# A change to a kernel

A Trainium2 kernel in raw Bass. Each change is traced through the code before it is run; then its result is given, and at the end why.

## The inputs

The reference program's inputs, by name, type and shape:

~~~text
L0_attn_x: float32 [4, 2048, 256]
L0_attn_qkv_w: float32 [256, 768]
L0_attn_qkv_b: float32 [768]
L0_attn_out_w: float32 [256, 256]
L0_attn_out_b: float32 [256]
L0_ffn_gate_w: float32 [16, 256]
L0_ffn_gate_bias: float32 [16]
L0_ffn_w1: float32 [16, 192, 256]
L0_ffn_w2: float32 [16, 256, 192]
L0_ffn_w3: float32 [16, 192, 256]
L0_ffn_ws1: float32 [192, 256]
L0_ffn_ws2: float32 [256, 192]
L0_ffn_ws3: float32 [192, 256]
L0_c: float32 [4, 256]
L0_wmod: float32 [256, 1536]
~~~

## The kernel

This version passes the check below. Parts that the changes do not touch are left out, as marked.

~~~python
from contextlib import ExitStack
import numpy as np
import concourse.bass as bass
from concourse import mybir
F32 = mybir.dt.float32
I32 = mybir.dt.int32
U32 = mybir.dt.uint32
BF16 = mybir.dt.bfloat16
ALU = mybir.AluOpType
ACT = mybir.ActivationFunctionType
AX = mybir.AxisListType
B, T, D, H, HD = 4, 2048, 256, 16, 16
N = B * T
NT = N // 128
E, I, G = 16, 192, 4
IH = I // 2
NE = E + 1
TOPK = 4
PARTS = 2
FIRST = (0, 32)
TILES = (32, 32)
MT = max(TILES)
NI = tuple(n * TOPK + E - 1 for n in TILES)
BIG = 1e30
EPS = 1e-5
XT, PT_, NP, XI, XS, YG, RB, XQ, YO = 3, 3, 5, 5, 6, 3, 8, 6, 3
OWN = 5
STEPS = [(c, kt) for c in range(4) for kt in range(4 * c + 4)]
W_PARTS = ((0, 3), (3, 6), (6, 9), (9, 12), (12, 15), (15, NE))
ROUTE_SLOTS = 167
LOADS = [(z, 64 * odd + row, odd, k, n) for odd in (0, 1)
         for z, row, k, n in ((0, 0, 0, 2), (0, 32, 0, 2), (1, 0, 0, 1), (1, 16, 0, 1), (1, 32, 1, 1), (1, 48, 1, 1))]
LOADS += [(z, 64 - 64 * odd + row, odd, k, 1) for odd in (0, 1) for z, row, k in ((0, 0, 2), (0, 16, 0), (1, 0, 0), (1, 16, 2))]
NL = len(LOADS)
class Arena:
    def __init__(self, nc, at, end=None):
        self.nc, self.at, self.end = nc, at, end
    def __call__(self, name, shape, dt):
        size = (int(np.prod(shape[1:])) * (2 if dt == BF16 else 4) + 31) // 32 * 32
        assert self.end is None or self.at + size <= self.end, name
        t = self.nc.alloc_sbuf_tensor_at(name, shape, dt, offset=self.at)
        self.at += size
        return t
class Sems(dict):
    def __init__(self, nc, ctx):
        self.nc, self.ctx = nc, ctx
    def __missing__(self, name):
        self[name] = self.ctx.enter_context(self.nc.semaphore(name))
        return self[name]
class Once:
    def __init__(self, eng):
        self.eng, self.seen = eng, {}
    def wait_ge(self, sem, value):
        if self.seen.get(sem.num, 0) < value:
            self.eng.wait_ge(sem, value)
            self.seen[sem.num] = value
class Order:
    def __init__(self):
        self.items, self.nth = [], {}
    def __call__(self, name, *at):
        seen = self.nth.setdefault(name, {})
        seen[at] = len(seen) + 1
        self.items.append((name, *at))
    def n(self, name, *at):
        return self.nth[name][at]
    def has(self, name, *at):
        return at in self.nth.get(name, {})
class Units:
    def __init__(self):
        self.count, self.names, self.bank, self.before = 0, [], {}, {}
        self.banks = [1, 7]
    def __call__(self, *item):
        n = len(self.banks)
        self.bank[item] = self.banks[self.count % n]
        self.before[item] = self.names[self.count - n] if self.count >= n else None
        self.names.append(item)
        self.count += 1
def max_items(g):
    for p in (0, 1):
        for t in range(16):
            for kc in range(t // 4 + 1):
                for j in (2 * p, 2 * p + 1):
                    yield ("max", g, j, t, kc)
def plan():
# ... lines 85 to 87 left out
    def unit(name, *at):
        if name in ("max", "nturn", "o_proj", "o_turn", "o_logits", "cnt"):
            u(name, *at)
        o(name, *at)
# ... lines 92 to 103 left out
    def maximum(item):
        unit(*item)
        g, j, t, kc = item[1:]
        if (j % 2, t, kc) == (1, 15, 3):
            o("neg", g, j // 2)
            turns.append([3, ("nturn", g, j // 2)])
        else:
            for x in list(turns):
                x[0] -= 1
                if x[0] == 0:
                    turns.remove(x)
                    unit(*x[1])
# ... lines 116 to 132 left out
    def fill(c):
        nonlocal filled
        if c >= 8:
            filled += 1
            while len(early) > total - total * filled // 96:
                maximum(early.pop(0))
# ... lines 139 to 169 left out
    u.banks = [4, 5, 6]
    late = []
    def tick():
        for x in list(late):
            x[0] -= 1
            if x[0] <= 0:
                late.remove(x)
                for item in x[1]:
                    o(*item)
    def project(b):
        stages = ("o_load", "o_proj", "o_x1", "o_stat", "o_h2", "o_turn", "o_logits")
        for it in range(16 + len(stages) - 1):
            for d in reversed(range(len(stages))):
                if 0 <= it - d < 16:
                    while stages[d] == "o_proj" and not o.has("on", b, 3, (it - d) // 4):
                        yield
                    unit(stages[d], b, it - d)
                    yield
    def route(p):
        o("route0", p)
        while not o.has("o_logits", (FIRST[p] + TILES[p] - 1) // 16, 15):
            yield
        o("sge", p)
        for k in range(ROUTE_SLOTS):
            if k in (81, 82):
                unit("cnt", p, k - 81)
            o("route", p, k)
            yield
# ... lines 198 to 211 left out
    def chain(*gens):
        for f in gens:
            yield from f
    def drain(f):
        for _ in f:
            pass
    def pumped(pumps):
        for x in pumps:
            x[1] += x[2]
            while x[1] >= 1:
                x[1] -= 1
                next(x[0], None)
    pend = []
    def values(g, i):
        c, kt = STEPS[i]
        o("pv", g, i)
        if kt == 4 * c + 3:
            o("oc", g // 4, g % 4, c)
            late.append([6, [("inv", g // 4, g % 4, c)]])
            late.append([10, [("on", g // 4, g % 4, c)]])
# ... lines 232 to 237 left out
    def maxima(upto):
        nonlocal done
        while done < upto:
            maximum(mu[done])
            done += 1
    def flat_turns():
        while turns:
            unit(*turns.pop(0)[1])
# ... lines 246 to 263 left out
        at = done
# ... lines 265 to 302 left out
    while pend:
        values(*pend.pop(0))
    o("w2")
    u.banks = [7]
    o("experts")
    def collect(p):
        o("yg", p, 0)
        o("yg", p, 1)
        for t in range(TILES[p]):
            if t + 2 < TILES[p]:
                o("yg", p, t + 2)
            yield
            while p > 0 and not o.has("fin", t):
                yield
            for j in range(TOPK):
                if j:
                    yield
                o("comb", p, t, j)
    jobs = [("x", 0, i) for i in range(NI[0])]
    jobs += [("x", 1, i) for i in range(NI[1])]
    jobs += [("s", i // 32, i) for i in range(NT)]
    def run(n0, n1, *pumps):
        pumps = [[f, 0.0, rate] for f, rate in pumps]
        for n in range(n0, min(n0 + XQ - 1, n1)):
            if not o.has("jload", n):
                o("jload", n)
        for m in range(n0, n1 + 3):
            for n in range(max(n0, m - 3), min(m, n1 - 1) + 1):
                if m - n == 0:
                    o("jin", n)
                    if jobs[n][0] == "s":
                        o("xload", n)
                    if n + XQ - 1 < n1:
                        o("jload", n + XQ - 1)
                elif m - n == 1:
                    o("jgate", n)
                elif m - n == 2:
                    o("jturn", n)
                else:
                    o("jdown", n)
                    if jobs[n][0] == "s":
                        o("fin", jobs[n][2])
            tick()
            pumped(pumps)
        for f in pumps:
            drain(f[0])
    def once(name, *at):
        while not o.has(name, *at):
            yield
# ... lines 352 to 356 left out
def program(nc, x, wqk, wv, bqk, bv, wo, ob, gw, gbias, w13, w2, cT, wmod, ropec, ropes, consts, fconst, out):
    def scratch(name, shape, dt=F32):
        return nc.dram_tensor(name, shape, dt, kind="Internal").ap()
# ... lines 360 to 367 left out
    o, u, jobs = plan()
    with ExitStack() as ctx:
        s = Sems(nc, ctx)
        PB = ctx.enter_context(nc.psum_tensor("PB", [128, 8, 512], F32))
        A = Arena(nc, (int(nc.sbuf_base) + 31) // 32 * 32)
        ident = A("ident", [128, 128], F32)
# ... lines 374 to 379 left out
        mx = A("mx", [128, 4, 16, 4], F32)
# ... lines 381 to 383 left out
        L = A("L", [128, NT, 16], F32)
# ... lines 385 to 387 left out
        tile_e = [tile_es[32 * p:32 * p + 1, :] for p in range(PARTS)]
        gw_s = A("gw_s", [128, 2, 16], F32)
        gbB = A("gbB", [128, 16], F32)
        FC = MT + NI[0] + 1 + 1 + 2 * E
# ... lines 392 to 397 left out
        xo = A("xo", [128, 2, 256], F32)
        h2t = A("h2t", [128, 3, 256], F32)
        lT = A("lT", [128, 2, 128], F32)
# ... lines 401 to 409 left out
        cnt, ntile, zidx, zpad = (A(f"R{n}", [128, 16], F32) for n in ("cnt", "ntile", "zidx", "zpad"))
# ... lines 411 to 415 left out
        ON = A("ON", [128, 4, T], F32)
        qo_at = A.at
        QO = A("QO", [128, 3, 4, T], BF16)
        ko_at = A.at
        KO = A("KO", [128, 3, 4, T], BF16)
        v_at = A.at
        V = A("V", [128, 2, 16, 68], F32)
        P = A("P", [128, NP, 2, 512], F32)
# ... lines 424 to 427 left out
        def A_(name, shape, dt, pools=pools):
            size = (int(np.prod(shape[1:])) * (2 if dt == BF16 else 4) + 31) // 32 * 32
            pool = next(p for p in [*pools, *late_pools] if p.at + size <= p.end)
            return pool(name, shape, dt)
# ... lines 432 to 458 left out
        mv = A_("mv", [128, 2, 4, 2], F32)
        ve = A_("ve", [128, 2, 4], F32)
        rstd = A_("rstd", [128, 2, 4], F32)
        W13 = [nc.alloc_sbuf_tensor_at(f"W13{f}", [128, NE, 2 * I], F32, offset=at) for f, at in ((0, qo_at), (1, ko_at))]
        w_end = NE * 2 * I * 4
        xq3 = nc.alloc_sbuf_tensor_at("xq", [128, 3, 256], F32, offset=ko_at + w_end)
        xT = nc.alloc_sbuf_tensor_at("xT", [128, 2, 2, 128], F32, offset=ko_at + w_end + 3 * 256 * 4)
        assert w_end + 5 * 256 * 4 <= set2
        A.at = qo_at + w_end
        W2 = [A("W20", [IH, NE, 256], F32)]
        GB = A("GB", [128, 4, 256], F32)
        assert A.at <= ko_at
        A.at = ko_at + w_end + 5 * 256 * 4
        W2.append(A("W21", [IH, NE, 256], F32))
        assert A.at <= v_at
        A.at = v_at
        sl = A("sl", [128, 2, I], F32)
        ha = A("ha", [128, 2, I], F32)
        haT = A("haT", [IH, 2, 2, 128], F32)
        yo2 = A("yo", [128, 2, 256], F32)
        xs = A("xs", [128, XS, 256], F32)
        yg = A("yg", [128, YG, 4, 256], F32)
        xq6 = A("xq6", [128, XQ - 3, 256], F32)
        yo = [yo2[:, 0], yo2[:, 1], mx[:, :, :, :].rearrange("p j t k -> p (j t k)")]
        xq = [*(xq3[:, k] for k in range(3)), *(xq6[:, k] for k in range(XQ - 3))]
        A.at = on_at
# ... lines 485 to 490 left out
        def nb(step):
            c, kt = STEPS[step]
            q0 = max(c * 512, kt * 128)
            return (c + 1) * 512 - q0, q0 - c * 512
        def diag(step):
            return STEPS[step][1] >= 4 * STEPS[step][0]
        def chunk(g, i):
            return 4 * g + STEPS[i][0]
        def pbuf(g, i, p):
            return (2 * (40 * g + i) + p) % NP
        def pbuf_before(g, i, p):
            k = 2 * (40 * g + i) + p - NP
            return None if k < 0 else (k // 2 // 40, k // 2 % 40)
        def cut(g, i, p):
            return o.n("cut", g, i, p)
# ... lines 506 to 575 left out
        def last_with(count, key):
            return count[key]
        freed = {}
        for item, before in u.before.items():
# ... lines 580 to 595 left out
                freed[item] = (s["L"], o.n(*before))
            elif name == "cnt":
                freed[item] = (s["cnt_v"], o.n(*before))
        def max_n(g, j):
            return o.n("max", g, j, 15, 3)
        pv_last = {g: o.n("pv", g, 39) for g in range(16)}
        n_logits = o.nth["o_logits"]
        def t_x1(i):
            return s[f"w_x1{i % XI}"], rows_done["w_x1", i]
        def t_h2(i):
            return s[f"w_h2{i % 3}"], rows_done["w_h2", i]
        two = o.items.index(("cnt", 1, 1))
        two = next(at[0] for name, *at in o.items[two:] if name == "jdown") + 1
        y_bank = {n: 6 if n < two or (n - two) % 2 == 0 else 7 for n in range(len(jobs))}
        y_free = {n: n if n <= two else n - 1 for n in range(1, len(jobs))}
        block = ctx.enter_context(nc.Block())
        @block.sync
        def _(sync):
# ... lines 614 to 616 left out
            def load_x(c):
                sync.dma_start(xt[:, c % XT], xch[c]).then_inc(s[f"l_x{c % XT}"], 16)
            def load_xi(b, t):
                i = 16 * b + t
                sync.dma_start(xin[:, i % XI], x[128 * i:128 * i + 128, :]).then_inc(s[f"l_xi{i % XI}"], 16)
            for name, *at in o.items:
# ... lines 623 to 742 left out
                elif name == "hs":
                    p, t = at
                    i, k = FIRST[p] + t, hs_slot[p, t]
                    q.wait_ge(s["routed"], p + 1)
                    q.wait_ge(*t_h2(i))
                    if t >= 3:
                        q.wait_ge(s[f"w_s{p}{k}"], s_done[p, t - 3])
                    sync.dma_start(hs[k], h2_d[128 * i:128 * i + 128, :]).then_inc(s[f"l_hs{k}"], 16)
                elif name == "w13":
                    lo, hi = W_PARTS[at[0]]
                    q.wait_ge(s["pv"], pv_last[14])
                    for f in (0, 1):
                        sync.dma_start(W13[f][:, lo:hi], w13[f, :, lo:hi]).then_inc(s["l_ew"], 16)
                elif name == "jload":
                    (n,) = at
                    kind, p, i = jobs[n]
                    q.wait_ge(s["pv"], pv_last[14 if n < 3 else 15])
                    if n >= XQ:
                        q.wait_ge(s["jt"], n - XQ + 1)
                    if kind == "s":
                        q.wait_ge(*t_h2(i))
                        sync.dma_start(xq[n % XQ], h2_d[128 * i:128 * i + 128, :]).then_inc(s[f"l_q{n % XQ}"], 16)
                    else:
                        for k in range(3):
                            q.wait_ge(s[f"w_s{p}{k}"], s_last[p, k])
                        sync.dma_start(xq[n % XQ], xg_d[p][128 * i:128 * i + 128, :]).then_inc(s[f"l_q{n % XQ}"], 16)
                elif name == "xload":
                    (n,) = at
                    kind, p, i = jobs[n]
                    if n - XS >= sum(NI):
                        q.wait_ge(s["fin"], o.n("fin", jobs[n - XS][2]))
                    q.wait_ge(s["pv"], pv_last[15])
                    q.wait_ge(*t_x1(i))
                    sync.dma_start(xs[:, n % XS], x1_d[128 * i:128 * i + 128, :]).then_inc(s[f"l_x1{n % XS}"], 16)
                elif name == "jdown":
                    (n,) = at
                    kind, p, i = jobs[n]
                    if kind == "x":
                        q.wait_ge(s["yo"], o.n("jdown", n))
                        sync.dma_start(y_d[p][128 * i:128 * i + 128, :], yo[n % YO]).then_inc(y_last[n][0], 16)
                elif name == "fin":
                    (i,) = at
                    n = sum(NI) + i
                    q.wait_ge(s["fin"], o.n("fin", i))
                    sync.dma_start(out[128 * i:128 * i + 128, :], yo[n % YO]).then_inc(y_last[n][0], 16)
                elif name == "second":
                    q.wait_ge(s["pv"], pv_last[15])
                    sync.dma_start(GB[:, :, :], mod_d[1].partition_broadcast(128)).then_inc(s["l_gb"], 16)
            for k in range(YO):
                q.wait_ge(s[f"w_y{k}"], n_out[k])
        @block.tensor
        def _(pe):
            q = Once(pe)
            pe_regs = [pe.alloc_register(f"expert{j}") for j in range(2 * RB)]
            regs = {}
            def expert(n):
                kind, p, i = jobs[n]
                if kind != "x":
                    return slice(E, E + 1)
                if (p, i) not in regs:
                    k = min(RB, NI[p] + 1 - i)
                    half = i // RB % 2 * RB
                    pe.load(pe_regs[half:half + k], tile_e[p][:, i:i + k])
                    for j in range(k):
                        regs[p, i + j] = pe.snap(pe_regs[half + j], min_val=0, max_val=E)
                return bass.ds(regs[p, i], 1)
            for name, *at in o.items:
# ... lines 810 to 914 left out
                elif name == "pv":
# ... lines 916 to 924 left out
                    if kt == 0:
                        if chunk(g, i):
                            q.wait_ge(s["oc"], chunk(g, i))
                        q.wait_ge(s["p0"], 1)
                    for j in range(4):
                        mm = pe.matmul(PB[32 * j:32 * j + 17, 7, c0:512], V[:, g % 2, kt, 17 * j:17 * j + 17],
                                       P[:, pbuf(g, i, j // 2), j % 2, 0:n], start=kt == 0, stop=True, skip_group_check=True)
                    mm.then_inc(s["pv"], 1)
                elif name == "o_proj":
                    b, t = at
                    bank = u.bank[item]
                    q.wait_ge(s["on"], o.n("on", b, 3, t // 4))
                    if u.bank[item] == 7:
                        q.wait_ge(s["oc"], 64)
                    if item in freed:
                        q.wait_ge(*freed[item])
                    for gi in range(4):
                        mm = pe.matmul(PB[:, bank, 0:256], ON[:, gi, 128 * t:128 * t + 128], wo_s[:, gi, :], start=gi == 0, stop=gi == 3)
                    mm.then_inc(s["proj"], 1)
                elif name == "o_turn":
                    b, t = at
                    i, bank = 16 * b + t, u.bank[item]
                    q.wait_ge(s["h2"], i + 1)
                    if u.bank[item] == 7:
                        q.wait_ge(s["oc"], 64)
                    q.wait_ge(*freed[item])
                    for f in (0, 1):
                        mm = pe.transpose(PB[:, bank, 128 * f:128 * f + 128], h2t[:, i % 3, 128 * f:128 * f + 128], ident[:, :])
                    mm.then_inc(s["o_turn"], 1)
                elif name == "o_logits":
                    b, t = at
                    i, bank = 16 * b + t, u.bank[item]
                    q.wait_ge(s["lT"], i + 1)
                    q.wait_ge(s["l_rt"], 48)
                    if u.bank[item] == 7:
                        q.wait_ge(s["oc"], 64)
                    q.wait_ge(*freed[item])
                    for f in (0, 1):
                        mm = pe.matmul(PB[:, bank, 0:16], lT[:, f, :], gw_s[:, f, :], start=f == 0, stop=f == 1)
                    mm.then_inc(s["logits"], 1)
                elif name == "cnt":
                    p, m = at
                    q.wait_ge(s["sel"], p + 1)
                    q.wait_ge(s["utri"], 2)
                    q.wait_ge(*freed[item])
                    pe.matmul(PB[:, u.bank[item], 0:512], (onesb, utri)[m][:, :], Rselb[:, :, :].rearrange("p t e -> p (t e)"),
                              start=True, stop=True).then_inc(s["cnt"], 1)
                elif name == "jin":
                    (n,) = at
                    k = n % 2
                    q.wait_ge(s[f"l_q{n % XQ}"], 16 * (n // XQ + 1))
                    if n >= 2:
                        q.wait_ge(s["xT"], n - 1)
                    else:
                        q.wait_ge(s["exp"], 1280)
# ... lines 980 to 982 left out
                elif name == "jgate":
                    (n,) = at
                    k, (kind, p, i) = n % 2, jobs[n]
                    q.wait_ge(s["xT"], n + 1)
                    if n >= 2:
                        q.wait_ge(s["ha"], n - 1)
                    q.wait_ge(s["routed"], p + 1)
                    q.wait_ge(s["l_ew"], 16 * 2 * len(W_PARTS))
                    for f in (0, 1):
                        mm = pe.matmul(PB[:, 2 + k, 0:2 * I], xT[:, k, f, :], W13[f][:, expert(n), :], start=f == 0, stop=f == 1)
                    mm.then_inc(s["gu"], 1)
                elif name == "jturn":
                    (n,) = at
                    k = n % 2
                    q.wait_ge(s["ha"], n + 1)
                    if n >= 2:
                        q.wait_ge(s["haT"], n - 1)
                    else:
                        q.wait_ge(s["mx"], o.n("max", 15, 3, 15, 3))
                        q.wait_ge(s["nl"], 32)
                        q.wait_ge(s["cnt_v"], 2)
                    for f in (0, 1):
                        mm = pe.transpose(PB[0:IH, 4 + k, 128 * f:128 * f + 128], ha[:, k, IH * f:IH * f + IH], ident[:, :])
                    mm.then_inc(s["ht"], 1)
                elif name == "jdown":
                    (n,) = at
                    k, bank = n % 2, y_bank[n]
                    q.wait_ge(s["haT"], n + 1)
                    q.wait_ge(s["l_ew2"], 16 * 6)
                    if n == 0:
                        q.wait_ge(s["L"], 48)
                    else:
                        q.wait_ge(s["yo"], y_free[n])
                    if n == two + 1:
                        q.wait_ge(s["cnt_v"], 4)
                    for f in (0, 1):
                        mm = pe.matmul(PB[:, bank, 0:256], haT[:, k, f, :], W2[f][:, expert(n), :], start=f == 0, stop=f == 1)
                    mm.then_inc(s["dn"], 1)
        @block.vector
        def _(dve):
# ... lines 1023 to 1028 left out
            q.wait_ge(s["c_v"], 2)
            dve.tensor_tensor(sc[:, :, :], cT_s[:, :, :], cr[:, :, :], ALU.mult).then_inc(s["c_v"], 1)
            dve.tensor_copy(ident[:, :], cons[:, 0, :]).then_inc(s["c_k"], 1)
            dve.memset(mx[:, :, :, :], -3.0e38).then_inc(s["c_k"], 1)
            dve.memset(mhalf[:, :], -0.5).then_inc(s["c_k"], 1)
            dve.memset(pick[:, :, :], 0.0).then_inc(s["c_k"], 1)
            dve.memset(tri[64:128, 0, 64:128], -BIG).then_inc(s["c_k"], 1)
            q.wait_ge(s["c_k"], 4)
            for lo, v, cols in ((0, 0, 0), (0, 1, 64), (64, 0, 0), (64, 1, 64)):
                half = slice(lo, lo + 64)
                dve.tensor_copy(pick[half, v, cols:cols + 64], cons[half, 0, lo:lo + 64]).then_inc(s["c_k"], 1)
                dve.tensor_copy(tri[half, v, cols:cols + 64], cons[half, 1, lo:lo + 64]).then_inc(s["c_k"], 1)
            dve.tensor_copy(tri[0:64, 0, 64:128], cons[0:64, 1, 64:128]).then_inc(s["c_k"], 1)
            step = [0]
# ... lines 1043 to 1052 left out
                def prev():
                    if step[0]:
                        q.wait_ge(s["rt"], step[0])
                def done(ins):
                    step[0] += 1
                    ins.then_inc(s["rt"], 1)
                def tt(out, a, b, op):
                    prev()
                    done(dve.tensor_tensor(out, a, b, op))
                def ts(out, a, s1, s2, op0, op1=None):
                    prev()
                    if op1 is None:
                        done(dve.tensor_scalar(out, a, s1, s2, op0))
                    else:
                        done(dve.tensor_scalar(out, a, s1, s2, op0, op1))
                def stt(out, a, scalar, b, op0, op1):
                    prev()
                    done(dve.scalar_tensor_tensor(out=out, in0=a, scalar=scalar, in1=b, op0=op0, op1=op1))
                def cp(out, a):
                    prev()
                    done(dve.tensor_copy(out, a))
                def fill(out, value):
                    prev()
                    done(dve.memset(out, value))
                def add_up(out, a):
                    prev()
                    done(dve.tensor_reduce(out, a, AX.X, ALU.add))
                def ranks(vals, rank, tmp, n):
                    for d in range(1, n):
                        tt(tmp[:, :, 0:n - d], vals[:, :, 0:n - d], vals[:, :, d:n], ALU.is_ge)
                        yield
                        tt(rank[:, :, d:n], rank[:, :, d:n], tmp[:, :, 0:n - d], ALU.add)
                        yield
                        stt(rank[:, :, 0:n - d], rank[:, :, 0:n - d], 1.0, tmp[:, :, 0:n - d], ALU.add, ALU.subtract)
                        yield
# ... lines 1088 to 1139 left out
                    dve.tensor_copy(dst, PB[:, bank, 0:16 * PT].rearrange("p (t e) -> p t e", e=16)).then_inc(s["cnt_v"], 1)
# ... lines 1141 to 1206 left out
                dve.tensor_copy(tile_e[p], tie).then_inc(s["routed"], 1)
# ... lines 1208 to 1210 left out
            for name, *at in o.items:
# ... lines 1212 to 1257 left out
                elif name == "rot":
                    c, z, half = at
                    tok = (c % 4) * 512
                    C, S = rC[:, tok:tok + 512], rS[:, tok:tok + 512]
# ... lines 1262 to 1282 left out
                    dve.tensor_reduce(mx[:, j, t, kc:kc + 1], PB[:, u.bank[item], 0:n], AX.X, ALU.max).then_inc(s["mx"], 1)
# ... lines 1284 to 1297 left out
                    dve.tensor_tensor(nh[:, p, 1, :], PB[0:32, bank, 0:128], nh[:, p, 0, :], ALU.subtract).then_inc(s["nl"], 1)
# ... lines 1299 to 1323 left out
                    dve.tensor_tensor(xo[:, i % 2], PB[:, u.bank[item], 0:256], obB[:, :], ALU.add).then_inc(s["xo"], 1)
# ... lines 1325 to 1338 left out
                elif name == "o_h2":
# ... lines 1340 to 1343 left out
                    if i >= 3:
                        q.wait_ge(s["o_turn"], i - 2)
                        q.wait_ge(*t_h2(i - 3))
                    dve.tensor_scalar(h2t[:, i % 3], xin[:, i % XI], mvf[:, k, 0:1], rsf[:, k:k + 1], ALU.subtract,
                                      ALU.mult).then_inc(s["xn2"], 1)
                elif name == "o_logits":
                    b, t = at
                    i = 16 * b + t
                    q.wait_ge(s["logits"], i + 1)
                    dve.tensor_copy(L[:, i, :], PB[:, u.bank[item], 0:16]).then_inc(s["L"], 1)
                elif name == "route":
                    next(routes[at[0]])
                elif name == "comb":
# ... lines 1357 to 1359 left out
                    if j == 0:
                        q.wait_ge(s["proj"], 64)
                        if p:
                            q.wait_ge(s["yo"], sum(NI) + t + 1)
                        dve.tensor_scalar(acc[:, t, :], yg[:, k, 0, :], wts[:, i, 0:1], None, ALU.mult).then_inc(s["cb"], 1)
                    else:
                        q.wait_ge(s["cb"], n - 1)
                        dve.scalar_tensor_tensor(out=acc[:, t, :], in0=yg[:, k, j, :], scalar=wts[:, i, j:j + 1], in1=acc[:, t, :],
                                                 op0=ALU.mult, op1=ALU.add).then_inc(s["cb"], 1)
                elif name == "jgate":
                    (n,) = at
                    k = n % 2
                    q.wait_ge(s["sl"], n + 1)
                    if n >= 2:
                        q.wait_ge(s["ht"], n - 1)
                    dve.tensor_tensor(ha[:, k], sl[:, k], PB[:, 2 + k, I:2 * I], ALU.mult).then_inc(s["ha"], 1)
                elif name == "jdown":
                    (n,) = at
                    k, bank, (kind, p, i) = n % YO, y_bank[n], jobs[n]
                    q.wait_ge(s["dn"], n + 1)
                    if n >= YO:
                        q.wait_ge(*y_last[n - YO])
                    else:
                        q.wait_ge(s["nm"], 32)
                    if kind == "x":
                        dve.tensor_copy(yo[k], PB[:, bank, 0:256]).then_inc(s["yo"], 1)
                    else:
                        q.wait_ge(s["cb"], o.n("comb", p, i - FIRST[p], TOPK - 1))
                        dve.tensor_tensor(yo[k], PB[:, bank, 0:256], acc[:, i - FIRST[p], :], ALU.add).then_inc(s["yo"], 1)
                elif name == "fin":
                    (i,) = at
                    n = sum(NI) + i
                    k = n % YO
                    q.wait_ge(s["yo"], n + 1)
                    q.wait_ge(s["l_gb"], 16)
                    dve.tensor_tensor(yo[k], yo[k], GB[:, i // 16], ALU.mult).then_inc(s["gm"], 1)
                    q.wait_ge(s["gm"], i + 1)
                    q.wait_ge(s[f"l_x1{n % XS}"], xs_done[n])
                    dve.tensor_tensor(yo[k], yo[k], xs[:, n % XS], ALU.add).then_inc(s["fin"], 1)
        @block.scalar
        def _(act):
            q = Once(act)
            q.wait_ge(s["l_mod"], 32)
            act.activation(ce[:, :, :], cT_s[:, :, :], ACT.Exp, scale=-1.0).then_inc(s["c_exp"], 1)
            for name, *at in o.items:
                item = (name, *at)
# ... lines 1406 to 1425 left out
                elif name == "hi":
# ... lines 1427 to 1429 left out
                    if c >= PT_:
                        q.wait_ge(s[f"w_p{w}"], w_done[c - PT_])
                    act.activation(pt[w][:, 0], r[:, c % 2], ACT.Copy).then_inc(s["p_hi"], 1)
                elif name == "lo":
                    (c,) = at
# ... lines 1435 to 1444 left out
                elif name == "exp":
# ... lines 1446 to 1449 left out
                    if before is not None:
                        q.wait_ge(s["pv"], o.n("pv", *before))
                    act.activation(P[:, pbuf(g, i, p), :, 0:n], PB[:, 2 * p:2 * p + 2, 0:n], ACT.Exp, scale=0.25).then_inc(s["exp"], 1)
                elif name == "oc":
                    b, gi, c = at
                    n = 4 * (4 * b + gi) + c
                    q.wait_ge(s["pv"], o.n("pv", 4 * b + gi, STEPS.index((c, 4 * c + 3))))
                    if n >= 2:
                        q.wait_ge(s["on"], n - 1)
                    act.activation(osb[:, n % 2], PB[:, 7, :], ACT.Copy).then_inc(s["oc"], 1)
                elif name == "o_turn":
                    b, t = at
                    i = 16 * b + t
                    q.wait_ge(s["o_turn"], i + 1)
                    if i:
                        q.wait_ge(s["logits"], i)
                    act.activation(lT[:, :, :], PB[:, u.bank[item], 0:256].rearrange("p (f q) -> p f q", f=2),
                                   ACT.Copy).then_inc(s["lT"], 1)
                elif name == "sge":
                    (p,) = at
                    q.wait_ge(s["L"], FIRST[p] + TILES[p])
                    if p:
                        q.wait_ge(s["w_t0"], 16)
                        q.wait_ge(s["w_z0"], 16 * E)
                        for k in range(3):
                            q.wait_ge(s[f"w_s0{k}"], s_last[0, k])
                    act.activation(Rsg[:, 0:TILES[p], :], L[:, FIRST[p]:FIRST[p] + TILES[p], :], ACT.Exp, scale=-1.0).then_inc(s["sge"], 1)
                elif name == "w2":
                    q.wait_ge(s["exp"], 1280)
                    for lo, hi in ((0, 6), (6, 12), (12, NE)):
                        for f in (0, 1):
                            act.dma_start(W2[f][:, lo:hi], w2[IH * f:IH * f + IH, lo:hi]).then_inc(s["l_ew2"], 16)
                elif name == "jin":
                    (n,) = at
                    k = n % 2
                    q.wait_ge(s["jt"], n + 1)
                    if n >= 2:
                        q.wait_ge(s["gu"], n - 1)
                    act.activation(xT[:, k], PB[:, k, 0:256].rearrange("p (f q) -> p f q", f=2), ACT.Copy).then_inc(s["xT"], 1)
                elif name == "jgate":
                    (n,) = at
                    k = n % 2
                    q.wait_ge(s["gu"], n + 1)
                    if n >= 2:
                        q.wait_ge(s["ha"], n - 1)
                    else:
                        q.wait_ge(s["pv"], pv_last[15])
                    act.activation(sl[:, k], PB[:, 2 + k, 0:I], ACT.Silu).then_inc(s["sl"], 1)
                elif name == "jturn":
                    (n,) = at
                    k = n % 2
                    q.wait_ge(s["ht"], n + 1)
                    if n >= 2:
                        q.wait_ge(s["dn"], n - 1)
                    act.activation(haT[:, k], PB[0:IH, 4 + k, 0:256].rearrange("p (f q) -> p f q", f=2), ACT.Copy).then_inc(s["haT"], 1)
        @block.gpsimd
        def _(pool):
            q = Once(pool)
# ... lines 1508 to 1512 left out
            for name, *at in o.items:
# ... lines 1514 to 1523 left out
                elif name == "rot":
                    c, z, half = at
                    q.wait_ge(s["rot"], 4 * c + 2 * z + half + 1)
                    if c >= 2:
                        q.wait_ge(s["p_rest"], c - 1)
                    pool.tensor_tensor(r[:, c % 2, 2 * z + half, :], ta[:, half], tb[:, half],
                                       (ALU.subtract, ALU.add)[half]).then_inc(s["rsum"], 1)
                elif name == "hi":
                    (c,) = at
# ... lines 1533 to 1622 left out
                elif name == "yg":
# ... lines 1624 to 1632 left out
                    for j in range(TOPK):
                        pool.indirect_dma_start(yg[:, k, j, :], None, y_d[p][:, :],
                                                bass.IndirectOffsetOnAxis(sidu[:, i, j:j + 1], 0)).then_inc(s[f"l_yg{k}"], 16)
def tables():
    inv = (1.0 / (np.float32(10000.0) ** (np.arange(0, HD, 2, dtype=np.float32) / np.float32(HD)))).astype(np.float32)
    fr = np.arange(T, dtype=np.float32)[:, None] * inv[None, :]
    rope = np.concatenate([np.sin(fr.astype(np.float64)), np.cos(fr.astype(np.float64))], -1).astype(np.float32)
    s, c = rope[:, 0::2].T, rope[:, 1::2].T
    k = np.arange(128)
    cons = np.zeros((128, 2, 128), np.float32)
    cons[:, 0, :] = np.eye(128, dtype=np.float32)
    cons[:, 1, :] = np.where(k[None, :] > k[:, None], np.float32(-BIG), np.float32(0))
    n = NI[0] + 1
    fcon = np.zeros((128, MT + n + 1 + 2 * E), np.float32)
    fcon[:, 0:MT] = 128 * np.arange(MT)
    fcon[:, MT:MT + n] = np.arange(n)
    fcon[:, MT + n] = k
    for p in range(PARTS):
        fcon[:, MT + 1 + n + E * p:MT + 1 + n + E * p + E] = (NI[p] + 1 + np.arange(E)[None, :]) * 128 + k[:, None]
    return np.ascontiguousarray(np.tile(c, (16, 1))), np.ascontiguousarray(np.tile(s, (16, 1))), cons, fcon
def kernel(L0_attn_x, L0_attn_qkv_w, L0_attn_qkv_b, L0_attn_out_w, L0_attn_out_b, L0_ffn_gate_w, L0_ffn_gate_bias,
# ... lines 1654 to 1664 left out
    w1 = np.concatenate([np.asarray(L0_ffn_w1), np.asarray(L0_ffn_ws1)[None]], 0)
    w3 = np.concatenate([np.asarray(L0_ffn_w3), np.asarray(L0_ffn_ws3)[None]], 0)
    w2 = np.concatenate([np.asarray(L0_ffn_w2), np.asarray(L0_ffn_ws2)[None]], 0)
    w13 = np.concatenate([w1, w3], 1).transpose(2, 0, 1).reshape(2, 128, NE, 2 * I)
    ropec, ropes, cons, fcon = tables()
    arrays = {
        "x": a(np.asarray(L0_attn_x).reshape(N, D)),
# ... lines 1672 to 1689 left out
    args = {n: nc.dram_tensor(f"in_{n}", v.shape, mybir.dt.from_np(v.dtype), kind="ExternalInput").ap()
            for n, v in arrays.items()}
    args["out"] = nc.dram_tensor("out_0", (N, D), F32, kind="ExternalOutput").ap()
# ... lines 1693 to 1696 left out
~~~

## The check

Each version is built for the chip and then run in the instruction-level simulator with its race detector on. The run must end, and the outputs must be finite and agree with the reference within bounds. A version can fail by a data race, a semaphore race, a deadlock, NaN or inf, wrong values, a read of memory that it has not written, or a refusal by the build. The simulator fills memory that was never written with NaN and refuses most reads of bytes that still belong to an earlier tile. The race detector takes semaphore waits and drains, with what follows from them, as order. Queue order serves between TensorE's matmuls and transposes, except in the row-tile case below; on another engine it does not order a compute instruction's write after an earlier compute instruction's read, whatever the distance. It also counts as data races, when nothing orders them, two engines on one PSUM bank and 32-partition quadrant, reads included; two matmuls from different row tiles of one tiling mode into one bank and quadrant; and two Pool instructions in which different Q7 cores both read or both write the same 16 partitions, the cores being counted from each operand's start partition. A wait on an engine's compute instruction covers its earlier compute instructions. Most reads of SBUF or PSUM bytes last written under another tensor's name are refused, padding included.

## Change 1, to the kernel above

~~~diff
--- before.py
+++ after.py
@@ -13,7 +13,7 @@
 N = B * T
 NT = N // 128
 E, I, G = 16, 192, 4
-IH = I // 2
+IH = I - 128
 NE = E + 1
 TOPK = 4
 PARTS = 2
@@ -303,7 +303,7 @@
     while pend:
         values(*pend.pop(0))
     o("w2")
-    u.banks = [7]
+    u.banks = [6, 7]
     o("experts")
     def collect(p):
         o("yg", p, 0)
@@ -327,21 +327,20 @@
             if not o.has("jload", n):
                 o("jload", n)
         for m in range(n0, n1 + 3):
-            for n in range(max(n0, m - 3), min(m, n1 - 1) + 1):
-                if m - n == 0:
-                    o("jin", n)
-                    if jobs[n][0] == "s":
-                        o("xload", n)
-                    if n + XQ - 1 < n1:
-                        o("jload", n + XQ - 1)
-                elif m - n == 1:
-                    o("jgate", n)
-                elif m - n == 2:
-                    o("jturn", n)
-                else:
-                    o("jdown", n)
-                    if jobs[n][0] == "s":
-                        o("fin", jobs[n][2])
+            if n0 <= m - 3:
+                o("jdown", m - 3)
+                if jobs[m - 3][0] == "s":
+                    o("fin", jobs[m - 3][2])
+            if m < n1:
+                if jobs[m][0] == "x":
+                    o("jw", m)
+                o("jin", m)
+                if jobs[m][0] == "s":
+                    o("xload", m)
+                if m + XQ - 1 < n1:
+                    o("jload", m + XQ - 1)
+            if n0 <= m - 1 < n1:
+                o("jgate", m - 1)
             tick()
             pumped(pumps)
         for f in pumps:
@@ -459,24 +458,27 @@
         mv = A_("mv", [128, 2, 4, 2], F32)
         ve = A_("ve", [128, 2, 4], F32)
         rstd = A_("rstd", [128, 2, 4], F32)
-        W13 = [nc.alloc_sbuf_tensor_at(f"W13{f}", [128, NE, 2 * I], F32, offset=at) for f, at in ((0, qo_at), (1, ko_at))]
+        assert ko_at - qo_at == 32 * 2 * I * 4 and NE <= 32
+        W13 = nc.alloc_sbuf_tensor_at("W13", [128, 2, 32, 2 * I], F32, offset=qo_at)
         w_end = NE * 2 * I * 4
         xq3 = nc.alloc_sbuf_tensor_at("xq", [128, 3, 256], F32, offset=ko_at + w_end)
         xT = nc.alloc_sbuf_tensor_at("xT", [128, 2, 2, 128], F32, offset=ko_at + w_end + 3 * 256 * 4)
         assert w_end + 5 * 256 * 4 <= set2
         A.at = qo_at + w_end
-        W2 = [A("W20", [IH, NE, 256], F32)]
+        W2 = [A("W20", [128, NE, 256], F32)]
         GB = A("GB", [128, 4, 256], F32)
         assert A.at <= ko_at
         A.at = ko_at + w_end + 5 * 256 * 4
         W2.append(A("W21", [IH, NE, 256], F32))
         assert A.at <= v_at
         A.at = v_at
-        sl = A("sl", [128, 2, I], F32)
-        ha = A("ha", [128, 2, I], F32)
-        haT = A("haT", [IH, 2, 2, 128], F32)
+        sl = A("sl", [128, 2, 256], F32)
+        haT = A("haT", [128, 2, 2, 128], F32)
         yo2 = A("yo", [128, 2, 256], F32)
+        ws_at = A.at
         xs = A("xs", [128, XS, 256], F32)
+        ws = nc.alloc_sbuf_tensor_at("ws", [128, 2, 2, 2 * I], F32, offset=ws_at)
+        assert A.at - ws_at >= 2 * 2 * 2 * I * 4
         yg = A("yg", [128, YG, 4, 256], F32)
         xq6 = A("xq6", [128, XQ - 3, 256], F32)
         yo = [yo2[:, 0], yo2[:, 1], mx[:, :, :, :].rearrange("p j t k -> p (j t k)")]
@@ -596,6 +598,11 @@
                 freed[item] = (s["L"], o.n(*before))
             elif name == "cnt":
                 freed[item] = (s["cnt_v"], o.n(*before))
+        start = o.items.index(("experts",))
+        after = {item for item in o.items[start:] if item in u.bank}
+        read_by = {"max": "mx", "nturn": "nl", "o_proj": "xo", "o_turn": "lT", "o_logits": "L", "cnt": "cnt_v"}
+        done_before = [(s[sem], sum(item[0] == name for item in o.items[:start])) for name, sem in read_by.items()]
+        banks_free = {6: done_before, 7: [(s["oc"], 64)]}
         def max_n(g, j):
             return o.n("max", g, j, 15, 3)
         pv_last = {g: o.n("pv", g, 39) for g in range(16)}
@@ -604,10 +611,6 @@
             return s[f"w_x1{i % XI}"], rows_done["w_x1", i]
         def t_h2(i):
             return s[f"w_h2{i % 3}"], rows_done["w_h2", i]
-        two = o.items.index(("cnt", 1, 1))
-        two = next(at[0] for name, *at in o.items[two:] if name == "jdown") + 1
-        y_bank = {n: 6 if n < two or (n - two) % 2 == 0 else 7 for n in range(len(jobs))}
-        y_free = {n: n if n <= two else n - 1 for n in range(1, len(jobs))}
         block = ctx.enter_context(nc.Block())
         @block.sync
         def _(sync):
@@ -752,7 +755,7 @@
                     lo, hi = W_PARTS[at[0]]
                     q.wait_ge(s["pv"], pv_last[14])
                     for f in (0, 1):
-                        sync.dma_start(W13[f][:, lo:hi], w13[f, :, lo:hi]).then_inc(s["l_ew"], 16)
+                        sync.dma_start(W13[:, f, lo:hi], w13[f, :, lo:hi]).then_inc(s["l_ew"], 16)
                 elif name == "jload":
                     (n,) = at
                     kind, p, i = jobs[n]
@@ -771,7 +774,7 @@
                     kind, p, i = jobs[n]
                     if n - XS >= sum(NI):
                         q.wait_ge(s["fin"], o.n("fin", jobs[n - XS][2]))
-                    q.wait_ge(s["pv"], pv_last[15])
+                    q.wait_ge(s["gu"], sum(NI))
                     q.wait_ge(*t_x1(i))
                     sync.dma_start(xs[:, n % XS], x1_d[128 * i:128 * i + 128, :]).then_inc(s[f"l_x1{n % XS}"], 16)
                 elif name == "jdown":
@@ -934,8 +937,9 @@
                     b, t = at
                     bank = u.bank[item]
                     q.wait_ge(s["on"], o.n("on", b, 3, t // 4))
-                    if u.bank[item] == 7:
-                        q.wait_ge(s["oc"], 64)
+                    if item in after:
+                        for wait in banks_free[u.bank[item]]:
+                            q.wait_ge(*wait)
                     if item in freed:
                         q.wait_ge(*freed[item])
                     for gi in range(4):
@@ -945,8 +949,9 @@
                     b, t = at
                     i, bank = 16 * b + t, u.bank[item]
                     q.wait_ge(s["h2"], i + 1)
-                    if u.bank[item] == 7:
-                        q.wait_ge(s["oc"], 64)
+                    if item in after:
+                        for wait in banks_free[u.bank[item]]:
+                            q.wait_ge(*wait)
                     q.wait_ge(*freed[item])
                     for f in (0, 1):
                         mm = pe.transpose(PB[:, bank, 128 * f:128 * f + 128], h2t[:, i % 3, 128 * f:128 * f + 128], ident[:, :])
@@ -956,8 +961,9 @@
                     i, bank = 16 * b + t, u.bank[item]
                     q.wait_ge(s["lT"], i + 1)
                     q.wait_ge(s["l_rt"], 48)
-                    if u.bank[item] == 7:
-                        q.wait_ge(s["oc"], 64)
+                    if item in after:
+                        for wait in banks_free[u.bank[item]]:
+                            q.wait_ge(*wait)
                     q.wait_ge(*freed[item])
                     for f in (0, 1):
                         mm = pe.matmul(PB[:, bank, 0:16], lT[:, f, :], gw_s[:, f, :], start=f == 0, stop=f == 1)
@@ -966,6 +972,9 @@
                     p, m = at
                     q.wait_ge(s["sel"], p + 1)
                     q.wait_ge(s["utri"], 2)
+                    if item in after:
+                        for wait in banks_free[u.bank[item]]:
+                            q.wait_ge(*wait)
                     q.wait_ge(*freed[item])
                     pe.matmul(PB[:, u.bank[item], 0:512], (onesb, utri)[m][:, :], Rselb[:, :, :].rearrange("p t e -> p (t e)"),
                               start=True, stop=True).then_inc(s["cnt"], 1)
@@ -988,35 +997,26 @@
                         q.wait_ge(s["ha"], n - 1)
                     q.wait_ge(s["routed"], p + 1)
                     q.wait_ge(s["l_ew"], 16 * 2 * len(W_PARTS))
-                    for f in (0, 1):
-                        mm = pe.matmul(PB[:, 2 + k, 0:2 * I], xT[:, k, f, :], W13[f][:, expert(n), :], start=f == 0, stop=f == 1)
+                    if kind == "x":
+                        q.wait_ge(s["ws"], n + 1)
+                    for m in range(3):
+                        for f in (0, 1):
+                            w = ws[:, k, f] if kind == "x" else W13[:, f, E]
+                            mm = pe.matmul(PB[:, 2 + k, 128 * m:128 * m + 128], w[:, 128 * m:128 * m + 128], xT[:, k, f, :],
+                                           start=f == 0, stop=f == 1)
                     mm.then_inc(s["gu"], 1)
-                elif name == "jturn":
-                    (n,) = at
-                    k = n % 2
-                    q.wait_ge(s["ha"], n + 1)
-                    if n >= 2:
-                        q.wait_ge(s["haT"], n - 1)
-                    else:
-                        q.wait_ge(s["mx"], o.n("max", 15, 3, 15, 3))
-                        q.wait_ge(s["nl"], 32)
-                        q.wait_ge(s["cnt_v"], 2)
-                    for f in (0, 1):
-                        mm = pe.transpose(PB[0:IH, 4 + k, 128 * f:128 * f + 128], ha[:, k, IH * f:IH * f + IH], ident[:, :])
-                    mm.then_inc(s["ht"], 1)
                 elif name == "jdown":
                     (n,) = at
-                    k, bank = n % 2, y_bank[n]
-                    q.wait_ge(s["haT"], n + 1)
+                    k, bank = n % 2, 4 + n % 2
+                    q.wait_ge(s["ha"], n + 1)
                     q.wait_ge(s["l_ew2"], 16 * 6)
-                    if n == 0:
-                        q.wait_ge(s["L"], 48)
+                    if n >= 2:
+                        q.wait_ge(s["yo"], n - 1)
                     else:
-                        q.wait_ge(s["yo"], y_free[n])
-                    if n == two + 1:
-                        q.wait_ge(s["cnt_v"], 4)
-                    for f in (0, 1):
-                        mm = pe.matmul(PB[:, bank, 0:256], haT[:, k, f, :], W2[f][:, expert(n), :], start=f == 0, stop=f == 1)
+                        for wait in done_before:
+                            q.wait_ge(*wait)
+                    for f, rows in ((0, 128), (1, IH)):
+                        mm = pe.matmul(PB[:, bank, 0:256], haT[0:rows, k, f, :], W2[f][0:rows, expert(n), :], start=f == 0, stop=f == 1)
                     mm.then_inc(s["dn"], 1)
         @block.vector
         def _(dve):
@@ -1371,11 +1371,12 @@
                     k = n % 2
                     q.wait_ge(s["sl"], n + 1)
                     if n >= 2:
-                        q.wait_ge(s["ht"], n - 1)
-                    dve.tensor_tensor(ha[:, k], sl[:, k], PB[:, 2 + k, I:2 * I], ALU.mult).then_inc(s["ha"], 1)
+                        q.wait_ge(s["dn"], n - 1)
+                    dve.tensor_tensor(haT[0:IH, k, 1, :], sl[0:IH, k, 128:256], PB[128 - IH:128, 2 + k, 128:256], ALU.mult)
+                    dve.tensor_tensor(haT[:, k, 0, :], sl[:, k, 0:128], PB[:, 2 + k, 256:384], ALU.mult).then_inc(s["ha"], 1)
                 elif name == "jdown":
                     (n,) = at
-                    k, bank, (kind, p, i) = n % YO, y_bank[n], jobs[n]
+                    k, bank, (kind, p, i) = n % YO, 4 + n % 2, jobs[n]
                     q.wait_ge(s["dn"], n + 1)
                     if n >= YO:
                         q.wait_ge(*y_last[n - YO])
@@ -1399,6 +1400,8 @@
         @block.scalar
         def _(act):
             q = Once(act)
+            act_regs = [act.alloc_register(f"weights{j}") for j in range(2 * RB)]
+            of = {}
             q.wait_ge(s["l_mod"], 32)
             act.activation(ce[:, :, :], cT_s[:, :, :], ACT.Exp, scale=-1.0).then_inc(s["c_exp"], 1)
             for name, *at in o.items:
@@ -1478,7 +1481,22 @@
                     q.wait_ge(s["exp"], 1280)
                     for lo, hi in ((0, 6), (6, 12), (12, NE)):
                         for f in (0, 1):
-                            act.dma_start(W2[f][:, lo:hi], w2[IH * f:IH * f + IH, lo:hi]).then_inc(s["l_ew2"], 16)
+                            act.dma_start(W2[f][0:(128, IH)[f], lo:hi], w2[128 * f:128 * f + (128, IH)[f], lo:hi]).then_inc(s["l_ew2"], 16)
+                elif name == "jw":
+                    (n,) = at
+                    k, (kind, p, i) = n % 2, jobs[n]
+                    q.wait_ge(s["routed"], p + 1)
+                    q.wait_ge(s["l_ew"], 16 * 2 * len(W_PARTS))
+                    if n >= 2:
+                        q.wait_ge(s["gu"], n - 1)
+                    else:
+                        q.wait_ge(s["pv"], pv_last[15])
+                    if (p, i) not in of:
+                        m, half = min(RB, NI[p] + 1 - i), i // RB % 2 * RB
+                        act.load(act_regs[half:half + m], tile_e[p][:, i:i + m])
+                        for j in range(m):
+                            of[p, i + j] = act.snap(act_regs[half + j], min_val=0, max_val=E)
+                    act.activation(ws[:, k], W13[:, :, bass.ds(of[p, i], 1), :].rearrange("p f o c -> p f (o c)"), ACT.Copy).then_inc(s["ws"], 1)
                 elif name == "jin":
                     (n,) = at
                     k = n % 2
@@ -1494,14 +1512,7 @@
                         q.wait_ge(s["ha"], n - 1)
                     else:
                         q.wait_ge(s["pv"], pv_last[15])
-                    act.activation(sl[:, k], PB[:, 2 + k, 0:I], ACT.Silu).then_inc(s["sl"], 1)
-                elif name == "jturn":
-                    (n,) = at
-                    k = n % 2
-                    q.wait_ge(s["ht"], n + 1)
-                    if n >= 2:
-                        q.wait_ge(s["dn"], n - 1)
-                    act.activation(haT[:, k], PB[0:IH, 4 + k, 0:256].rearrange("p (f q) -> p f q", f=2), ACT.Copy).then_inc(s["haT"], 1)
+                    act.activation(sl[:, k], PB[:, 2 + k, 0:256], ACT.Silu).then_inc(s["sl"], 1)
         @block.gpsimd
         def _(pool):
             q = Once(pool)
@@ -1665,7 +1676,7 @@
     w1 = np.concatenate([np.asarray(L0_ffn_w1), np.asarray(L0_ffn_ws1)[None]], 0)
     w3 = np.concatenate([np.asarray(L0_ffn_w3), np.asarray(L0_ffn_ws3)[None]], 0)
     w2 = np.concatenate([np.asarray(L0_ffn_w2), np.asarray(L0_ffn_ws2)[None]], 0)
-    w13 = np.concatenate([w1, w3], 1).transpose(2, 0, 1).reshape(2, 128, NE, 2 * I)
+    w13 = np.concatenate([w1, w3[:, 128:], w3[:, :128]], 1).transpose(2, 0, 1).reshape(2, 128, NE, 2 * I)
     ropec, ropes, cons, fcon = tables()
     arrays = {
         "x": a(np.asarray(L0_attn_x).reshape(N, D)),
~~~

### Trace

1. The diff, hunk by hunk.
- `IH` goes 96 -> 64.
- `u.banks` after the `w2` item goes `[7]` -> `[6, 7]`.
- `run`: `jturn` is gone and `jw` is new, for "x" jobs only. The order in trip m is jdown(m-3), jw(m), jin(m), xload/jload, jgate(m-1).
- `W13` is one tensor `[128, 2, 32, 384]`. `W20` has 128 rows, `ha` is removed, `sl` is 256 wide, `haT` has 128 rows, and `ws` lies over `xs`.
- `after`, `done_before` and `banks_free` are new. `y_bank` and `y_free` are gone.
- SP: `W13` slices are renamed, and `xload` waits for `gu`.
- PE: o_proj/o_turn/o_logits/cnt get bank waits, jgate swaps its operands, and jdown uses banks 4/5 with K = 128 then 64.
- DVE: jgate makes two products into `haT`. jdown reads banks 4/5.
- ACT: registers are added, the W2 loads are recut, `jw` is new, `sl` widens, `jturn` is removed.
- Host: `w13` column order.

2. Space. QO is 3\*4\*2048\*2 = 49152 bytes and 32\*2\*192\*4 = 49152, so the assert holds and `W13[:, 1]` starts exactly at `ko_at`. `w_end` = 17\*384\*4 = 26112. W20 adds 17408, giving 43520, and GB adds 4096, giving 47616, below 49152. From `v_at`: sl 2048, haT 2048, yo 2048, so `ws_at` is at 6144. xs is 6\*1024 = 6144 and ws is 2\*2\*384\*4 = 6144, so `>=` holds with equality. yg runs 12288 to 24576 and xq6 to 27648, inside V + P = 8704 + 20480 = 29184.

3. Arithmetic of the new layout. Host columns are w1 0..191, w3 128..191, w3 0..127. With the weights stationary, output block m holds channels 128m.. on partitions and tokens on columns. Block 0 is w1 0..127. Block 1 has w1 128..191 on partitions 0..63 and w3 128..191 on 64..127. Block 2 is w3 0..127. DVE multiplies `sl[0:64, k, 128:256]` by `PB[64:128, 2 + k, 128:256]`, which matches channels 128..191. It multiplies `sl[:, k, 0:128]` by `PB[..., 256:384]`, which matches 0..127. W20 gets w2 rows 0..127 and W21 rows 128..191. jdown contracts 128 then 64 rows and yields tokens by 256. The values agree.

4. Do three `start` groups in one bank destroy each other? Per the Trainium skill's PSUM page, a first matmul clears the bits of the whole bank and not its data. Block 0 has both its matmuls before block 1 starts, so nothing still accumulates when its bits go. The f = 1 matmul of block 1 finds its bits set and adds.

5. Is the first DVE product legal, with inputs at partitions 0 (SBUF) and 64 (PSUM)? The VectorE page places its hang and the back end's refusal on two SBUF inputs in different quadrants. Here only `sl` is in SBUF and only one input is in PSUM. Output and input counts are both 64. `haT[64:128, k, 1]` is never written, but jdown reads `haT[0:64]`, so no unwritten byte is used.

6. The K = 64 matmul follows a K = 128 one into the same bank. Are these different row tiles of one mode? Both start at row 0 and their sizes differ, so these two are not different row tiles of one mode. Queue order serves.

7. `jw` operand: input `[128, 2, (1 384)]`, with a step of 32\*384 = 12288 elements between halves, which fits 16 bits. The index is at most E = 16 of 32. Only entries 0..16 are read, all written by the `w13` DMAs under the name `W13`, and `l_ew` reaches 16\*2\*6 = 192 before the read. Bytes from 26112 on belong to W20, xq and so on, and the access does not touch them. If the detector used a bounding range it would meet the W2 DMAs, but the two rows themselves are disjoint from them.

8. `ws` slots. jw(0), jw(1) wait for `pv_last[15]`, so V and P are dead. jw(2) waits gu >= 1, meaning jgate(0) has read slot 0; jw(285) waits gu >= 284, job 283. PE waits ws >= n+1. `xload` waits gu >= 286 = sum(NI), the last reading job being 285. Its reads are complete before `xs` is overwritten, and PE's wait on `ws` carries the ACT writes. Could SP block a producer? xload(286) stands at m = 286, or later if runs are split. jgate(285) needs xq data loaded trips earlier and stores of earlier jobs, issued before xload. SP moves on.

9. Registers. ACT loads `tile_e[p][:, i:i+8]` after `routed` >= p+1. At i = 136, min(8, 144-136) = 8. Each value is used at most once, before its half is reloaded. PE now first calls `expert(n)` at jdown(n), after jgate(n) waited for `routed`. Does ACT's wait for routed 2 at jw(143) make a cycle? ACT jin(143), directly behind, already needs `jt`, hence the xg load, hence the p = 1 scatter, which follows routing. Nothing on ACT lies between the two, so no new cycle forms.

10. The job pipeline, m = 10. PE: jdown(7) waits ha >= 8 and yo >= 6; jin(10) waits xT >= 9; jgate(9) waits xT >= 10, ws >= 10, ha >= 8. ACT: jw(10) waits gu >= 9, from PE's trip 9; jin(10); jgate(9) waits gu >= 10, ha >= 8. DVE: jgate(9) waits sl >= 10 and dn >= 8, given by PE's jdown(7) in the same trip. That jdown needs ha 8 from trip 8. First trips: m = 0 has jw(0) and jin(0); m = 1 has jgate(0), with no ha or dn wait; m = 3 has jdown(0). Tail trips lack jw and jin, and jdown(n1-1) lands at m = n1+2. No cycle.

11. One `ha` increment covers two DVE products, since a wait on an engine's compute instruction covers its earlier compute instructions. The `sl` slot is reused after ha >= n-1, and the `haT` slot after dn >= n-1. In banks 2/3, ACT reads before DVE by `sl`, and PE rewrites after `ha`.

12. Waits that left with jturn: mx, nl, cnt_v for banks 4/5. jdown(0) now waits `done_before`, which names a reader semaphore for all six unit kinds, counted before `experts`. All those readers precede it, so no deadlock. From n = 2, yo >= n-1 frees bank 4 + n%2. The alias `yo[2]` = mx: DVE's jdown(2) waits dn, which follows PE's wait on mx, so the earlier reduces are ordered; `nm` still guards its readers.

13. Banks 6/7. The first two new units have a `before` from the three-bank rotation, possibly on another bank. Is bank 6 then free? `banks_free[6]` waits every earlier reader, and bank 7 waits oc 64. From the third unit on, `before` is the unit two back, on the same bank. The printed `cnt` and `o_logits` entries name the reader; the other entries of `freed` are left out. Experts no longer use 6 or 7, so units and jobs share no bank.

14. W20 now reaches partitions 96..127 over QO. Its DMA still waits exp 1280, which ends the score matmuls; the reads of QO by maxima come before. `ws` and `act.load` add no other memory.

15. Weighing. No fault was found. The riskiest new access is `ws` over `xs`, closed by `q.wait_ge(s["gu"], sum(NI))`. Next is the strided, register-indexed read of `W13`, closed by the `l_ew` and `routed` waits. Left open are the hidden `freed` lines and how exactly a dynamic access is bounded. The forecast is a pass.

Verdict before the run: it passes the check (chance of passing: 80 in 100).

### Result

The version passed the check. It also gave the right result on a Trainium2 chip.

## Why change 1 passed

A near version failed with a data race:

~~~text
PsumBankConflict: PSUM bank conflict (core 0): PE WRITE(PB) and the earlier Activation READ(PB) both use PSUM bank 6, partitions 0-31, and nothing orders them: the earlier instruction is Activation instruction #1527 and engine PE is only synchronized with Activation instructions through #1526.
Prior Instruction I-46846 : ACT Activation wait:S[logits]>=53 out=[dt.float32@lT_73_set:[[256, 128], [1, 256]]] in=[dt.float32@PB_set+3072:[[4096, 128], [1, 256]], 0, 1, 0] func=ActivationFunctionType.Copy  update:S[lT]++1
[cut]
~~~

From that version to this one:

~~~diff
--- before.py
+++ after.py
@@ -601,5 +601,6 @@
         start = o.items.index(("experts",))
         after = {item for item in o.items[start:] if item in u.bank}
-        done_before = [(s["mx"], o.n("max", 15, 3, 15, 3)), (s["nl"], 32), (s["cnt_v"], 2), (s["L"], 48)]
+        read_by = {"max": "mx", "nturn": "nl", "o_proj": "xo", "o_turn": "lT", "o_logits": "L", "cnt": "cnt_v"}
+        done_before = [(s[sem], sum(item[0] == name for item in o.items[:start])) for name, sem in read_by.items()]
         banks_free = {6: done_before, 7: [(s["oc"], 64)]}
         def max_n(g, j):
~~~

The tightest place is the switch from `u.banks = [4, 5, 6]` to `[6, 7]`. `before` is the unit two back in issue order. For the first two units after the switch, that unit need not have used the same bank, so `freed` alone can name the wrong reader. Bank 6 may still be under an ACT read.

The message shows this. ACT reads `PB_set+3072`, which is bank 6 (6 * 512), for the `o_turn` that waits `logits` >= 53. It raises `lT` to 54. PE was synchronized only through the ACT instruction before it. The near version's `done_before` had `mx`, `nl`, `cnt_v` and `L` at 48, with no `lT` entry, and 48 logits do not cover that transpose. The PE writer is not printed. It is likely the first unit after the switch that takes bank 6, since experts no longer use that bank.

The new list counts, for each unit kind, the items before `experts` and waits on that kind's reader semaphore, `lT` and `xo` included. From the third unit on, `before` is again on the same bank. The deciding rule is stated in the check and the message: two engines on one bank and quadrant need order, reads included. The Trainium skill's PSUM page reports such overlaps as a hardware error. In the kernel before the change, later units used bank 7 only.

The trace in hindsight. The forecast was right. Step 13 decided it: it asked whether bank 6 is free when `before` comes from the three-bank rotation, and closed it with `banks_free[6]`. Step 12 had noted that all six kinds have a reader semaphore. Step 13 rested partly on left-out `freed` lines, and step 14's "the reads of QO by maxima come before" named no line. The pass settles for the simulator that the strided, register-indexed `W13` read meets no W2 load. The chip result shows that the K = 64 matmul after K = 128, and the product with inputs at partitions 0 and 64, gave right values there.

To carry over. When the set of rotating PSUM banks changes in mid-kernel, check for the first use of each bank in the new set that the wait covers that bank's last reader. A "unit n back" rule names it only once the new rotation has filled.
